# A change to a kernel

A Trainium2 kernel in raw Bass. Each change is traced through the code before it is run; then its result is given, and at the end why.

## The inputs

From the reference program:

~~~python
kernel_name = 'mk_gnn_preln_d2_gnn_r8_5d7da8'
~~~

The reference program's inputs, by name, type and shape:

~~~text
x: float32 [6250, 512]
src: int32 [100000]
dst: int32 [100000]
edge_attr_4: float32 [100000, 4]
edge_attr_8: float32 [100000, 8]
L0_gnn_W0: float32 [512, 512]
L0_gnn_b0: float32 [512]
L0_gnn_lw0: float32 [512, 512]
L0_gnn_lb0: float32 [512]
L0_gnn_g0: float32 [512]
L0_gnn_be0: float32 [512]
L0_gnn_W1: float32 [512, 512]
L0_gnn_b1: float32 [512]
L0_gnn_lw1: float32 [512, 512]
L0_gnn_lb1: float32 [512]
L0_gnn_g1: float32 [512]
L0_gnn_be1: float32 [512]
L0_gnn_pw: float32 [512, 512]
L0_gnn_pb: float32 [512]
L1_gnn_W_up0: float32 [128, 128]
L1_gnn_W_up1: float32 [128, 128]
L1_gnn_W_mlp1: float32 [8, 64]
L1_gnn_W_mlp2: float32 [64, 64]
L1_gnn_W_mlp3: float32 [64, 64]
L1_gnn_W_mlp4: float32 [64, 512]
L1_gnn_W_out0: float32 [256, 128]
L1_gnn_W_out1: float32 [256, 128]
~~~

## The kernel

This version passes the check below. Parts that the changes do not touch are left out, as marked.

~~~python
from contextlib import ExitStack
import concourse.bass as bass
from concourse import mybir
P = 128
N, D, E = 6250, 512, 100000
NW = (N + P - 1) // P
NPAD = NW * P
TAIL = N - (NW - 1) * P
NT = 784
NG = NT // 2
NB = 8
NF = 4
NU = 4
KC = D // P
HID = 64
RB = 8
EPS = 1e-5
SILU_2MOM = 1.679177
AVG = 10.0
ALU = mybir.AluOpType
ACT = mybir.ActivationFunctionType
F32 = mybir.dt.float32
BF16 = mybir.dt.bfloat16
F16 = mybir.dt.float16
I32 = mybir.dt.int32
X = mybir.AxisListType.X
def build(nc, a, out):
    with ExitStack() as ctx:
        def sb(name, shape, dt=F32):
            return ctx.enter_context(nc.sbuf_tensor(name, shape, dt))
        def sem(name):
            return ctx.enter_context(nc.semaphore(name))
        def dram(name, shape, dt=F32):
            return nc.dram_tensor(name, shape, dt).ap()
        hid_d = dram("hid_d", (NG, P, P))
        tab_d = [dram("tab0_d", (NPAD, 2 * D), F16), dram("tab1_d", (NPAD, 2 * D), F16)]
        r0_d = dram("r0_d", (NPAD, D))
        x1_d = dram("x1_d", (NPAD, D))
        up_d = dram("up_d", (NPAD, D))
        ext_d = dram("ext_d", (2, NG))
        rng_d = dram("rng_d", (NW, 2), I32)
        bank = [ctx.enter_context(nc.psum_tensor(f"bank{i}", [P, D], F32)) for i in range(8)]
        src_i = sb("src_i", [P, NT], I32)
        dst_f = sb("dst_f", [P, NT])
        y_t = sb("y_t", [P, NT * 4])
        ident = sb("ident", [P, P])
        iota = sb("iota", [P, P])
        iota_w = sb("iota_w", [P, P])
        zeros = sb("zeros", [P, D], BF16)
        eps = sb("eps", [P, 1])
        rdeg = sb("rdeg", [P, NW])
        dinv = sb("dinv", [P, NW])
        dinv2 = sb("dinv2", [P, NW])
        rng = sb("rng", [1, 2 * NW], I32)
        dup = sb("dup", [P, 2, NW])
        dse = sb("dse", [P, 2, NW])
        rse = sb("rse", [P, 2, NW])
        bound = sb("bound", [P, 2, 8])
        dense_w = sb("dense_w", [P, 5, KC, D])
        W = {k: dense_w[:, i, :, :] for i, k in enumerate(("W0", "lw0", "W1", "lw1", "pw"))}
# ... lines 61 to 68 left out
        ring_h = ring[:, :].bitcast(F16).rearrange("p (b k n) -> p b k n", b=NB, k=2)
        ring_u = ring[:, 0:NU * 2 * D].rearrange("p (b k n) -> p b k n", b=NU, k=2)
        early = [ring[:, i * NT:(i + 1) * NT] for i in range(5)]
        dst_i, hi_i, lo_i = (t.bitcast(I32) for t in early[0:3])
        hi_f, lo_f = early[3:5]
        dst_g = ring[0:NG // 4, 5 * NT:5 * NT + 1024].bitcast(I32)
# ... lines 75 to 95 left out
        tn = sb("tn", [P, 2, D])
        t32 = sb("t32", [P, 2, D])
        tout = sb("tout", [P, 2, 2 * D], F16)
# ... lines 99 to 104 left out
        idx = sb("idx", [P, NB, 2], I32)
# ... lines 106 to 109 left out
        AT = sb("AT", [P, 8, P])
# ... lines 111 to 127 left out
        def s(name):
            return sem(name)
# ... lines 130 to 132 left out
        s_cst, s_wz, s_wsc, s_rcol = s("constants_ready"), s("weights_zeroed"), s("weights_scaled"), s("ranges_ready")
# ... lines 134 to 139 left out
        x_in = [s(f"x_in{i}") for i in range(2)]
# ... lines 141 to 144 left out
        n_g, n_t32, n_hi = s("norm_times_g"), s("norm_table_f32"), s("norm_table_high")
        def peeled(eng, stages):
            depth = max(d for d, _ in stages)
            for w in range(depth + 1):
                for d, f in stages:
                    if w - d >= 0:
                        f(w - d)
            with eng.Fori(depth + 1, NW) as w:
                for d, f in stages:
                    f(w - d)
            for w in range(NW, NW + depth):
                for d, f in stages:
                    if w - d < NW:
                        f(w - d)
        def after(eng, sm, w, per=1):
            if isinstance(w, int):
                if w > 0:
                    eng.wait_ge(sm, w * per)
            else:
                eng.wait_ge(sm, w * per)
        def looped(eng, body, n):
            body(0)
            with eng.Fori(1, n) as i:
                body(i)
        def rows(t, w):
            return t[w * P:(w + 1) * P, :] if isinstance(w, int) else t[bass.ds(w * P, P), :]
        def col(t, w):
            return t[:, w:w + 1] if isinstance(w, int) else t[:, bass.ds(w, 1)]
        def window_range(eng, w):
            at = w * 2
            if isinstance(w, int):
                la, ha = rng[0:1, at:at + 1], rng[0:1, at + 1:at + 2]
            else:
                la, ha = rng[0:1, bass.ds(at, 1)], rng[0:1, bass.ds(w * 2 + 1, 1)]
            return eng.value_load(la, min_val=0, max_val=NG - 2), eng.value_load(ha, min_val=2, max_val=NG)
        def pick(eng, sel, lo, hi, body):
            if hi - lo == 1:
                body(lo)
                return
            mid = (lo + hi) // 2
            with eng.If(sel < mid):
                pick(eng, sel, lo, mid, body)
            with eng.Else():
                pick(eng, sel, mid, hi, body)
        def over_windows(eng, window):
            window(0)
            window(1)
            with eng.Fori(2, NW - 1) as w:
                window(w)
            window(NW - 1)
        block = ctx.enter_context(nc.Block())
        def gcn_sems(L):
            names = ("used", "onehot", "arrived", "sum_done", "agg_ready", "self_in", "self_high", "self_done",
                     "turned", "at_a", "at_b", "dense_done", "y_read", "relu_done", "r_stored", "tab_stored",
                     "stats", "std", "scale", "tn", "t32", "high", "tout", "r0_in", "xs_ready", "xs_turned", "xT_ready",
                     "proj_done", "x_in", "x1_ready", "x1_stored", "h_ready", "h_turned", "hT_ready", "up_done",
                     "up_ready", "up_stored")
            S = {k: s(f"gcn{L}_{k}") for k in names}
            S["got"] = [s(f"gcn{L}_gathered{k}") for k in range(NF)]
            return S
        G = [gcn_sems(0), gcn_sems(1)]
        w_bank = [[bank[2], bank[3]], [bank[7], bank[5]]]
        m_bank = [bank[4], bank[6]]
        M = {k: s("tp_" + k) for k in (
            "idx_ready", "w_done", "w13", "t2", "q0", "p2", "u_used", "w_read", "onehot", "seg_done",
            "sum_done", "mA", "mB", "turned", "mT_a", "mT_b", "o_done", "x1_in", "out_ready", "stored")}
        M["got"] = [s(f"tp_gathered{k}") for k in range(NU)]
        M["hid_in"] = [s(f"tp_hidden_in{k}") for k in range(2)]
        @block.sync
        def _(sp):
            for t, k in ((src_i[:, :], "src_t"), (dst_i, "dst_t"), (dst_g, "dst_g"), (y_t[:, :], "ea_t")):
                sp.dma_start(t, a[k]).then_inc(s_edge, 16)
            for k in bia:
                sp.dma_start(bia[k][:, :], a[k].rearrange("(a d) -> a d", a=1).broadcast_to([P, D])).then_inc(s_small, 16)
            sp.dma_start(wup[:, 0, :], a["W_up0"]).then_inc(s_small, 16)
            sp.dma_start(wup[:, 1, :], a["W_up1"]).then_inc(s_small, 16)
            sp.dma_start(wo[:, 0:2, :], a["W_out0"].rearrange("(c p) n -> p c n", p=P)).then_inc(s_small, 16)
            sp.dma_start(wo[:, 2:4, :], a["W_out1"].rearrange("(c p) n -> p c n", p=P)).then_inc(s_small, 16)
            sp.wait_ge(s_wz, 3)
            for t, k, n in ((w1, "W_mlp1", RB), (w2, "W_mlp2", HID), (w3, "W_mlp3", HID)):
                for h in range(2):
                    sp.dma_start(t[h * n:(h + 1) * n, h * HID:(h + 1) * HID], a[k]).then_inc(s_small, 16)
            for h in range(2):
                for c, f in enumerate((0, 2, 1, 3)):
                    sp.dma_start(w4[h * HID:(h + 1) * HID, c * P:(c + 1) * P],
                                 a["W_mlp4"][:, f * P:(f + 1) * P]).then_inc(s_small, 16)
# ... lines 231 to 240 left out
            def load_x(j):
                for b in range(2):
                    if not isinstance(j, int) or j > 0:
                        sp.wait_ge(n_h, j * 2 - 1 + b)
                    sp.dma_start(xin[:, b, :], a["x"][bass.ds((j * 2 + b) * P, P), :]).then_inc(x_in[b], 16)
            def store_table(j):
                for b in range(2):
                    sp.wait_ge(n_out, j * 2 + 1 + b)
                    sp.dma_start(tab_d[0][bass.ds((j * 2 + b) * P, P), :], tout[:, b, :]).then_inc(t_st[b], 16)
            load_x(0)
            with sp.Fori(0, NW // 2 - 1) as j:
                load_x(j + 1)
                store_table(j)
            sp.wait_ge(n_h, NW - 2)
            sp.dma_start(xin[0:TAIL, 0, :], a["x"][N - TAIL:N, :]).then_inc(x_in[0], 16)
            store_table(NW // 2 - 1)
            sp.wait_ge(n_out, NW)
            sp.dma_start(tab_d[0][(NW - 1) * P:, :], tout[:, 0, :]).then_inc(t_st[0], 16)
            sp.wait_ge(t_st[0], 16 * (NW // 2 + 1))
            sp.wait_ge(t_st[1], 16 * (NW // 2))
            for L in range(2):
                S = G[L]
                def self_rows(w, S=S, L=L):
                    after(sp, S["self_done"], w)
                    sp.dma_start(tw[:, :], rows(tab_d[L], w)).then_inc(S["self_in"], 16)
                def store_r(w, S=S):
                    sp.wait_ge(S["relu_done"], w + 1)
                    sp.dma_start(rows(r0_d, w), r[:, :]).then_inc(S["r_stored"], 16)
                def store_tab(w, S=S):
                    sp.wait_ge(S["tout"], w + 1)
                    sp.dma_start(rows(tab_d[1], w), tout[:, 0, :]).then_inc(S["tab_stored"], 16)
                def load_r0(w, S=S):
                    after(sp, S["xs_ready"], w)
                    sp.dma_start(r0w[:, :], rows(r0_d, w)).then_inc(S["r0_in"], 16)
                def load_x(w, S=S):
                    after(sp, S["x1_ready"], w)
                    if isinstance(w, int) and w == NW - 1:
                        sp.dma_start(xw[0:TAIL, :], a["x"][N - TAIL:N, :]).then_inc(S["x_in"], 16)
                    else:
                        sp.dma_start(xw[:, :], rows(a["x"], w)).then_inc(S["x_in"], 16)
                def store_x1(w, S=S):
                    sp.wait_ge(S["x1_ready"], w + 1)
                    sp.dma_start(rows(x1_d, w), x1[:, :]).then_inc(S["x1_stored"], 16)
                def store_up(w, S=S):
                    sp.wait_ge(S["up_ready"], w + 1)
                    sp.dma_start(rows(up_d, w), uo[:, :]).then_inc(S["up_stored"], 16)
                c = sp.alloc_register(f"sp_gcn{L}_count")
                sp.reg_mov(c, 1)
                def relay(w, S=S, c=c):
                    lo, hi = window_range(sp, w)
                    with sp.Fori(lo, hi) as g:
                        n = sp.snap(c)
                        def arrived(b):
                            sp.wait_ge(S["got"][b], sp.snap((n + (NF - 1)) // NF * 32))
                            sp.nop().then_inc(S["arrived"], 1)
                            sp.reg_add(c, c, 1)
                        pick(sp, sp.snap(n % NF), 0, NF, arrived)
                def load_ef(j):
                    for b in range(2):
                        if not isinstance(j, int) or j > 0:
                            sp.wait_ge(m1, j * 2 - 1 + b)
                        sp.dma_start(ef[:, b, :], a["ef_t"][:, bass.ds((j * 2 + b) * D, D)]).then_inc(ef_in[b], 16)
                def store_hid(j):
                    for b in range(2):
                        sp.wait_ge(a3, j * 2 + 1 + b)
                        sp.dma_start(hid_d[bass.ds((j * 2 + b) * 4, 4), :, :].rearrange("g p e -> p g e"),
                                     hC[:, b, :].rearrange("p (g e) -> p g e", g=4)).then_inc(hid_out[b], 16)
                if L == 0:
                    peeled(sp, [(0, relay), (0, load_ef), (0, self_rows), (4, store_hid), (3, store_r), (3, store_tab)])
                    sp.wait_ge(S["r_stored"], 16 * NW)
                    sp.wait_ge(S["tab_stored"], 16 * NW)
                else:
                    peeled(sp, [(0, relay), (0, self_rows), (2, load_r0), (5, store_x1), (4, load_x), (7, store_up)])
                    sp.wait_ge(S["x1_stored"], 16 * NW)
                    sp.wait_ge(S["up_stored"], 16 * NW)
            sp.wait_ge(hid_out[0], 16 * (NG // 8))
            sp.wait_ge(hid_out[1], 16 * (NG // 8))
            c = sp.alloc_register("sp_tp_count")
            sp.reg_mov(c, 1)
            def hidden(w):
                lo, hi = window_range(sp, w)
                with sp.Fori(lo, hi) as g:
                    n = sp.snap(c)
                    def load(b):
                        sp.wait_ge(M["w_done"], n)
                        sp.reg_add(c, c, 1)
                        sp.dma_start(hid[:, b, :], hid_d[bass.ds(g, 1), :, :].rearrange("g p e -> p (g e)")).then_inc(
                            M["hid_in"][b], 16)
                    pick(sp, sp.snap(n % 2), 0, 2, load)
            def load_x1(w):
                after(sp, M["out_ready"], w)
                sp.dma_start(xw[:, :], rows(x1_d, w)).then_inc(M["x1_in"], 16)
            def store_out(w):
                sp.wait_ge(M["out_ready"], w + 1)
                if isinstance(w, int) and w == NW - 1:
                    sp.dma_start(out[N - TAIL:N, :], x1[0:TAIL, :]).then_inc(M["stored"], 16)
                else:
                    sp.dma_start(rows(out, w), x1[:, :]).then_inc(M["stored"], 16)
            peeled(sp, [(0, hidden), (2, store_out), (1, load_x1)])
            sp.wait_ge(M["stored"], 16 * NW)
        @block.gpsimd
        def _(g_):
            g_.iota(iota_i[:, :], [[1, P]], base=0, channel_multiplier=0).then_inc(s_cst, 1)
            g_.iota(pid_i[:, :], [[1, 1]], base=0, channel_multiplier=1).then_inc(s_cst, 1)
            g_.iota(asc_i[:, :], [[1, NG]], base=1, channel_multiplier=0).then_inc(s_cst, 1)
            g_.iota(wlo_i[:, :], [[1, 1]], base=0, channel_multiplier=P).then_inc(s_cst, 1)
            g_.memset(eps[:, :], EPS).then_inc(s_cst, 1)
            g_.memset(zeros[:, :], 0.0).then_inc(s_cst, 1)
            g_.memset(w1[:, :], 0.0).then_inc(s_wz, 1)
            g_.memset(w2[:, :], 0.0).then_inc(s_wz, 1)
            g_.memset(w3[:, :], 0.0).then_inc(s_wz, 1)
            def norm_tiles(j, bs):
                for b in bs:
                    g_.wait_ge(n_t, j * 2 + 1 + b)
                    g_.tensor_tensor(tn[:, b, :], tn[:, b, :], bia["g0"][:, :], ALU.mult).then_inc(n_g, 1)
                for b in bs:
                    g_.wait_ge(n_hi, j * 2 + 1 + b)
                    g_.tensor_tensor(tout[:, b, D:], t32[:, b, :], tout[:, b, 0:D], ALU.subtract).then_inc(n_out, 1)
            looped(g_, lambda j: norm_tiles(j, (0, 1)), NW // 2)
            norm_tiles(NW // 2, (0,))
            def gathers(S, table, name, buffers, ring_v, idx_t, idx_by_pool):
                c = g_.alloc_register(f"pool_{name}_count")
                g_.reg_mov(c, 1)
                d = g_.alloc_register(f"pool_{name}_issued")
                g_.reg_mov(d, 0)
                def body(w):
                    lo, hi = window_range(g_, w)
                    with g_.Fori(lo, hi) as g:
                        n = g_.snap(c)
                        if idx_by_pool:
                            g_.wait_ge(S["u_used"], n)
                        else:
                            g_.wait_ge(S["onehot"], n)
                            g_.reg_add(c, c, 1)
                            g_.wait_ge(S["arrived"], n)
                            g_.reg_add(d, d, 1)
                        def gather(b):
                            if idx_by_pool:
                                g_.tensor_copy(idx_t[:, b, :], src_i[:, bass.ds(g * 2, 2)]).then_inc(S["idx_ready"], 1)
                                g_.wait_ge(S["idx_ready"], c)
                                g_.reg_add(c, c, 1)
                            for k in range(2):
                                g_.indirect_dma_start(ring_v[:, b, k, :], None, table,
                                                      bass.IndirectOffsetOnAxis(idx_t[:, b, k:k + 1], 0)).then_inc(S["got"][b % len(S["got"])], 16)
                        pick(g_, g_.snap(n % buffers), 0, buffers, gather)
                peeled(g_, [(0, body)])
            g_.wait_ge(s_edge, 64)
            g_.wait_ge(s_rld, 16)
            g_.wait_ge(t_st[0], 16 * (NW // 2 + 1))
            g_.wait_ge(t_st[1], 16 * (NW // 2))
            gathers(G[0], tab_d[0], "gcn0", NB, ring_h, idx, False)
            g_.wait_ge(G[0]["tab_stored"], 16 * NW)
            gathers(G[1], tab_d[1], "gcn1", NB, ring_h, idx, False)
            g_.wait_ge(G[1]["up_stored"], 16 * NW)
            gathers(M, up_d, "tp", NU, ring_u, idx, True)
        @block.scalar
        def _(ac):
            ac.wait_ge(s_small, 16 * (len(bia) + 4 + 6 + 8))
            ac.mul(w1[:, :], w1[:, :], RB ** -0.5)
            for t in (w2, w3):
                ac.mul(t[:, :], t[:, :], SILU_2MOM * HID ** -0.5)
            ac.mul(w4[:, 0:3 * P], w4[:, 0:3 * P], SILU_2MOM * HID ** -0.5)
            ac.mul(w4[:, 3 * P:], w4[:, 3 * P:], SILU_2MOM * HID ** -0.5 * 3 ** -0.5)
            ac.mul(wup[:, :, :], wup[:, :, :], P ** -0.5)
            ac.mul(wo[:, :, :], wo[:, :, :], (2 * P) ** -0.5 / AVG)
            ac.drain()
            ac.nop().then_inc(s_wsc, 1)
            ac.wait_ge(deg_ready, 1)
            ac.activation(rdeg[:, :], rdeg[:, :], ACT.Sqrt).then_inc(deg_sq, 1)
            def norm_tiles(base, j, bs):
                for b in bs:
                    ac.wait_ge(n_st1, base + 1 + b)
                    ac.activation(mv[:, b, 2:3], mv[:, b, 1:2], ACT.Sqrt, bias=eps[:, 0:1]).then_inc(n_sd1, 1)
                for b in bs:
                    ac.wait_ge(n_rs1, base + 1 + b)
                    ac.activation(hrel[:, b, :], xin[:, b, :], ACT.Relu, bias=mv[:, b, 4:5],
                                  scale=mv[:, b, 3:4]).then_inc(n_h, 1)
                for b in bs:
                    ac.wait_ge(n_st2, base + 1 + b)
                    ac.activation(mv[:, b, 2:3], mv[:, b, 1:2], ACT.Sqrt, bias=eps[:, 0:1]).then_inc(n_sd2, 1)
                for b in bs:
                    ac.wait_ge(n_rs2, base + 1 + b)
                    ac.activation(tn[:, b, :], hrel[:, b, :], ACT.Identity, bias=mv[:, b, 4:5],
                                  scale=mv[:, b, 3:4]).then_inc(n_t, 1)
                for b in bs:
                    ac.wait_ge(n_t32, base + 1 + b)
                    after(ac, t_st[b], j, 16)
                    ac.copy(tout[:, b, 0:D], t32[:, b, :]).then_inc(n_hi, 1)
            looped(ac, lambda j: norm_tiles(j * 2, j, (0, 1)), NW // 2)
            norm_tiles(NW - 1, NW // 2, (0,))
            ac.wait_ge(s_rld, 16)
            for L in range(2):
                S = G[L]
                def self_high(w, S=S, L=L):
                    ac.wait_ge(S["self_in"], (w + 1) * 16)
                    after(ac, S["self_done"], w)
                    ac.mul(hw0[:, :], tw[:, 0:D], col(rse[:, L, :], w)).then_inc(S["self_high"], 1)
                def aggregate(w, S=S, L=L):
                    ac.wait_ge(S["sum_done"], w + 1)
                    after(ac, S["turned"], w)
                    ac.mul(agg[:, :], bank[0][:, :], col(dse[:, L, :], w)).then_inc(S["agg_ready"], 1)
                def copy_at(w, S=S):
                    ac.wait_ge(S["turned"], w + 1)
                    after(ac, S["dense_done"], w)
                    ac.copy(AT[:, 0:4, :], bank[1][:, :].rearrange("p (c n) -> p c n", c=4)).then_inc(S["at_a"], 1)
                def relu_r(w, S=S, L=L):
                    ac.wait_ge(S["y_read"], w + 1)
                    if L == 0:
                        after(ac, S["r_stored"], w, 16)
                    else:
                        after(ac, S["xs_ready"], w)
                    ac.activation(r[:, :], yb[:, :], ACT.Relu).then_inc(S["relu_done"], 1)
                def std(w, S=S):
                    ac.wait_ge(S["stats"], w + 1)
                    ac.activation(mv[:, 0, 2:3], mv[:, 0, 1:2], ACT.Sqrt, bias=eps[:, 0:1]).then_inc(S["std"], 1)
                def scaled(w, S=S):
                    ac.wait_ge(S["scale"], w + 1)
                    ac.activation(tn[:, 0, :], r[:, :], ACT.Identity, bias=mv[:, 0, 4:5],
                                  scale=mv[:, 0, 3:4]).then_inc(S["tn"], 1)
                def high(w, S=S):
                    ac.wait_ge(S["t32"], w + 1)
                    after(ac, S["tab_stored"], w, 16)
                    ac.copy(tout[:, 0, 0:D], t32[:, 0, :]).then_inc(S["high"], 1)
                def copy_xT(w, S=S):
                    ac.wait_ge(S["xs_turned"], w + 1)
                    after(ac, S["proj_done"], w)
                    ac.copy(xT[:, :, :], bank[4][:, :].rearrange("p (c n) -> p c n", c=4)).then_inc(S["xT_ready"], 1)
                def relu_h(w, S=S):
                    ac.wait_ge(S["scale"], w + 1)
                    after(ac, S["h_turned"], w)
                    ac.activation(hrel[:, 0, :], x1[:, :], ACT.Relu, bias=mv[:, 0, 4:5],
                                  scale=mv[:, 0, 3:4]).then_inc(S["h_ready"], 1)
                def copy_hT(w, S=S):
                    ac.wait_ge(S["h_turned"], w + 1)
                    after(ac, S["up_done"], w)
                    ac.copy(hT[:, :, :], bank[6][:, :].rearrange("p (c n) -> p c n", c=4)).then_inc(S["hT_ready"], 1)
                def up_out(w, S=S):
                    ac.wait_ge(S["up_done"], w + 1)
                    after(ac, S["up_stored"], w, 16)
                    ac.copy(uo[:, :], bank[7][:, :]).then_inc(S["up_ready"], 1)
                def act1(j):
                    for b in range(2):
                        ac.wait_ge(m1, j * 2 + 1 + b)
                        if not isinstance(j, int) or j > 0:
                            ac.wait_ge(m2, j * 2 - 1 + b)
                        ac.activation(hA[:, b, :], bank[4 + b][:, :], ACT.Silu).then_inc(a1, 1)
                def act2(j):
                    for b in range(2):
                        ac.wait_ge(m2, j * 2 + 1 + b)
                        if not isinstance(j, int) or j > 0:
                            ac.wait_ge(m3, j * 2 - 1 + b)
                        ac.activation(hB[:, b, :], bank[6 + b][:, :], ACT.Silu).then_inc(a2, 1)
                def act3(j):
                    for b in range(2):
                        after(ac, hid_out[b], j, 16)
                        ac.wait_ge(m3, j * 2 + 1 + b)
                        ac.activation(hC[:, b, :], bank[4 + b][:, :], ACT.Silu).then_inc(a3, 1)
# ... lines 498 to 510 left out
            def weigh(g):
                n = ac.snap(c)
                def pair(u):
# ... lines 514 to 516 left out
                    ac.drain()
                    ac.wait_ge(M["got"][u], ac.snap((n + (NU - 1)) // NU * 32))
                    for k in range(2):
                        ins = ac.mul(q0[:, b, k, :], ring_u[:, u, k, P:2 * P], yg[:, b, 4 * k + 1:4 * k + 2])
                    ins.then_inc(M["q0"], 1)
                    ac.wait_ge(M["w_done"], n + 2)
                    ac.wait_ge(M["u_used"], n + (NU - 1))
                    for k in range(2):
                        ins = ac.mul(w13[:, k, :], w_bank[k][0][:, 0:2 * P], yg[:, b, 4 * k:4 * k + 1])
# ... lines 526 to 535 left out
            def first_pair(w):
                lo, hi = window_range(ac, w)
                ac.reg_mov(lo_r, lo)
                ac.reg_mov(hi_r, hi)
                weigh(lo)
            def rest(w):
                with ac.Fori(ac.snap(lo_r) + 1, ac.snap(hi_r)) as g:
                    weigh(g)
            def keep_a(w):
                ac.wait_ge(M["sum_done"], w + 1)
                after(ac, M["turned"], w)
                ac.copy(mA[:, :], bank[0][:, :]).then_inc(M["mA"], 1)
            def copy_mT(w):
                ac.wait_ge(M["turned"], w + 1)
                after(ac, M["o_done"], w)
                ac.copy(mT[:, 0:4, :], bank[4][:, :].rearrange("p (c n) -> p c n", c=4)).then_inc(M["mT_a"], 1)
            def window(w):
                rest(w)
                if not isinstance(w, int) or w < NW - 1:
                    first_pair(w + 1)
                keep_a(w)
                copy_mT(w)
            first_pair(0)
            over_windows(ac, window)
        @block.vector
        def _(ve):
            ve.wait_ge(s_edge, 64)
            ve.tensor_scalar(hi_i[:, :], dst_i[:, :], 7, None, ALU.arith_shift_right)
            ve.tensor_scalar(lo_i[:, :], dst_i[:, :], 127, None, ALU.bitwise_and)
            ve.tensor_copy(dst_f[:, :], dst_i[:, :])
            for h in range(2):
                dg = dst_g[:, :].rearrange("p (q e) -> p q e", q=4)
                ve.tensor_reduce(ext[:, h, :], dg, X, ALU.min if h == 0 else ALU.max)
            ve.drain()
            ve.nop().then_inc(s_gext, 1)
            ve.tensor_copy(hi_f[:, :], hi_i[:, :])
            ve.tensor_copy(lo_f[:, :], lo_i[:, :])
            ve.wait_ge(s_cst, 6)
            ve.tensor_copy(iota[:, :], iota_i[:, :])
            ve.tensor_copy(pid[:, :], pid_i[:, :])
            ve.tensor_copy(asc[:, :], asc_i[:, :])
            ve.tensor_copy(wlo[:, :], wlo_i[:, :])
            ve.drain()
            ve.tensor_scalar(ident[:, :], iota[:, :], pid[:, 0:1], None, ALU.is_equal)
            ve.wait_ge(s_small, 16 * (len(bia) + 4 + 6 + 8))
            ve.tensor_tensor(bia["b0"][:, :], bia["b0"][:, :], bia["lb0"][:, :], ALU.add)
            ve.tensor_tensor(bia["b1"][:, :], bia["b1"][:, :], bia["lb1"][:, :], ALU.add)
            ve.wait_ge(s_extld, 16)
            ve.tensor_scalar(rcol[:, 4:5], wlo[:, :], float(P), None, ALU.add)
            ve.tensor_scalar(rtmp[:, :], asc[:, :], -1.0, float(NG + 1), ALU.mult, ALU.add)
            ve.drain()
            ve.scalar_tensor_tensor(out=rtmp2[:, :], in0=extb[:, 1, :], scalar=wlo[:, 0:1], in1=rtmp[:, :],
                                    op0=ALU.is_ge, op1=ALU.mult)
# ... lines 589 to 628 left out
            ve.wait_ge(deg_sum, 1)
            ve.tensor_scalar(rdeg[:, :], bank[6][:, 0:NW], 1.0, None, ALU.add).then_inc(deg_ready, 1)
            ve.wait_ge(deg_sq, 1)
            ve.reciprocal(dinv[:, :], rdeg[:, :])
# ... lines 633 to 638 left out
            ve.drain()
            ve.nop().then_inc(deg_ready, 1)
            def stats(src, b):
                ve.bn_stats(st[:, b, :], src)
                ve.drain()
                return ve.bn_aggr(mv[:, b, 0:2], st[:, b, :])
            def scale(b, dcol=None):
                ve.reciprocal(mv[:, b, 3:4], mv[:, b, 2:3])
                ve.drain()
                if dcol is not None:
                    ve.tensor_tensor(mv[:, b, 3:4], mv[:, b, 3:4], dcol, ALU.mult)
                    ve.drain()
                return ve.scalar_tensor_tensor(out=mv[:, b, 4:5], in0=mv[:, b, 0:1], scalar=-1.0, in1=mv[:, b, 3:4],
                                               op0=ALU.mult, op1=ALU.mult)
            def affine(b, dst, g, be, dcol):
                ve.tensor_tensor(tn[:, b, :], tn[:, b, :], g[:, :], ALU.mult)
                ve.drain()
                return ve.scalar_tensor_tensor(out=dst, in0=be[:, :], scalar=dcol, in1=tn[:, b, :],
                                               op0=ALU.mult, op1=ALU.add)
            def norm_tiles(base, j, bs):
                for b in bs:
                    ve.wait_ge(x_in[b], (j + 1) * 16)
                    stats(xin[:, b, :], b).then_inc(n_st1, 1)
                for b in bs:
                    ve.wait_ge(n_sd1, base + 1 + b)
                    scale(b).then_inc(n_rs1, 1)
                for b in bs:
                    ve.wait_ge(n_h, base + 1 + b)
                    stats(hrel[:, b, :], b).then_inc(n_st2, 1)
                for b in bs:
                    ve.wait_ge(n_sd2, base + 1 + b)
                    scale(b, col(dup[:, 0, :], base + b)).then_inc(n_rs2, 1)
                for b in bs:
                    ve.wait_ge(n_g, base + 1 + b)
                    if not isinstance(j, int) or j > 0:
                        ve.wait_ge(n_out, base - 1 + b)
                    ve.scalar_tensor_tensor(out=t32[:, b, :], in0=bia["be0"][:, :], scalar=col(dup[:, 0, :], base + b),
                                            in1=tn[:, b, :], op0=ALU.mult, op1=ALU.add).then_inc(n_t32, 1)
            looped(ve, lambda j: norm_tiles(j * 2, j, (0, 1)), NW // 2)
            norm_tiles(NW - 1, NW // 2, (0,))
            ve.wait_ge(s_rld, 16)
            for L in range(2):
                S = G[L]
                c = ve.alloc_register(f"dve_gcn{L}_count")
                ve.reg_mov(c, 1)
                ve.tensor_copy(iota_w[:, :], iota[:, :])
                def onehots(w, S=S, c=c):
                    lo, hi = window_range(ve, w)
                    ve.drain()
                    with ve.Fori(lo, hi) as g:
                        n = ve.snap(c)
                        ve.wait_ge(S["used"], n)
                        ve.tensor_copy(idx[:, bass.ds(n % NB, 1), :].rearrange("p b k -> p (b k)"),
                                       src_i[:, bass.ds(g * 2, 2)])
                        ve.tensor_tensor(ohp[:, bass.ds(n % NB, 1), :, :].rearrange("p b k e -> p (b k) e"),
                                         iota_w[:, :].unsqueeze(1).broadcast_to([P, 2, P]),
                                         dst_f[:, bass.ds(g * 2, 2)].unsqueeze(2).broadcast_to([P, 2, P]),
                                         ALU.is_equal).then_inc(S["onehot"], 1)
                        ve.reg_add(c, c, 1)
                    ve.drain()
                    ve.tensor_scalar(iota_w[:, :], iota_w[:, :], float(P), None, ALU.add)
                def self_rows(w, S=S, L=L):
                    ve.wait_ge(S["self_high"], w + 1)
                    after(ve, S["turned"], w)
                    ve.scalar_tensor_tensor(out=hw[:, :], in0=tw[:, D:], scalar=col(rse[:, L, :], w), in1=hw0[:, :],
                                            op0=ALU.mult, op1=ALU.add)
                    ve.drain()
                    ve.wait_ge(S["agg_ready"], w + 1)
                    ve.scalar_tensor_tensor(out=agg[:, :], in0=hw[:, :], scalar=col(dinv2, w), in1=agg[:, :],
                                            op0=ALU.mult, op1=ALU.add).then_inc(S["self_done"], 1)
                def copy_at(w, S=S):
                    ve.wait_ge(S["turned"], w + 1)
                    after(ve, S["dense_done"], w)
                    ve.tensor_copy(AT[:, 4:8, :], bank[2][:, :].rearrange("p (c n) -> p c n", c=4)).then_inc(S["at_b"], 1)
                def add_bias(w, S=S, L=L):
                    ve.wait_ge(S["dense_done"], w + 1)
                    after(ve, S["relu_done"], w)
                    ve.tensor_tensor(yb[:, :], bank[3][:, :], bia["b0" if L == 0 else "b1"][:, :],
                                     ALU.add).then_inc(S["y_read"], 1)
                def second_norm(w, S=S):
                    ve.wait_ge(S["relu_done"], w + 1)
                    stats(r[:, :], 0).then_inc(S["stats"], 1)
                    ve.wait_ge(S["std"], w + 1)
                    scale(0, col(dup[:, 1, :], w)).then_inc(S["scale"], 1)
                    ve.wait_ge(S["tn"], w + 1)
                    affine(0, t32[:, 0, :], bia["g1"], bia["be1"], col(dup[:, 1, :], w)).then_inc(S["t32"], 1)
                    ve.wait_ge(S["high"], w + 1)
                    ve.tensor_tensor(tout[:, 0, D:], t32[:, 0, :], tout[:, 0, 0:D], ALU.subtract).then_inc(S["tout"], 1)
                def project_in(w, S=S):
                    ve.wait_ge(S["relu_done"], w + 1)
                    ve.wait_ge(S["r0_in"], (w + 1) * 16)
                    after(ve, S["xs_turned"], w)
                    ve.tensor_tensor(xs[:, :], r[:, :], r0w[:, :], ALU.add).then_inc(S["xs_ready"], 1)
                def residual(w, S=S):
                    ve.wait_ge(S["x_in"], (w + 1) * 16)
                    ve.wait_ge(S["proj_done"], w + 1)
                    after(ve, S["x1_stored"], w, 16)
                    after(ve, S["h_ready"], w)
                    ve.tensor_tensor(x1[:, :], bank[5][:, :], bia["pb"][:, :], ALU.add)
                    ve.drain()
                    ve.tensor_tensor(x1[:, :], x1[:, :], xw[:, :], ALU.add).then_inc(S["x1_ready"], 1)
                    ve.drain()
                    stats(x1[:, :], 0).then_inc(S["stats"], 1)
                    ve.wait_ge(S["std"], w + 1)
                    scale(0).then_inc(S["scale"], 1)
                if L == 0:
                    peeled(ve, [(0, onehots), (2, copy_at), (1, self_rows), (3, add_bias), (3, second_norm)])
# ... lines 746 to 790 left out
            def first_pair(w):
                lo, hi = window_range(ve, w)
                ve.reg_mov(lo_r, lo)
                ve.reg_mov(hi_r, hi)
                messages(lo)
            def rest(w):
                with ve.Fori(ve.snap(lo_r) + 1, ve.snap(hi_r)) as g:
                    messages(g)
                ve.drain()
                ve.tensor_scalar(iota_w[:, :], iota_w[:, :], float(P), None, ALU.add)
                ve.drain()
            def keep_b(w):
                ve.wait_ge(M["sum_done"], w + 1)
                after(ve, M["turned"], w)
                ve.tensor_copy(mB[:, :], bank[1][:, :]).then_inc(M["mB"], 1)
            def copy_mT(w):
                ve.wait_ge(M["turned"], w + 1)
                after(ve, M["o_done"], w)
                ve.tensor_copy(mT[:, 4:8, :], m_bank[1][:, :].rearrange("p (c n) -> p c n", c=4)).then_inc(M["mT_b"], 1)
            def finish(w):
                ve.wait_ge(M["x1_in"], (w + 1) * 16)
                ve.wait_ge(M["o_done"], w + 1)
                after(ve, M["stored"], w, 16)
                ve.tensor_tensor(x1[:, 0:P], xw[:, 0:P], bank[6][:, 0:P], ALU.add)
                ve.tensor_tensor(x1[:, P:].rearrange("p (v m) -> p v m", m=3), xw[:, P:].rearrange("p (v m) -> p v m", m=3),
                                 bank[6][:, P:].rearrange("p (m v) -> p v m", m=3), ALU.add).then_inc(M["out_ready"], 1)
            def window(w):
                rest(w)
                if not isinstance(w, int) or w > 0:
                    finish(w - 1)
                if not isinstance(w, int) or w < NW - 1:
                    first_pair(w + 1)
                keep_b(w)
                copy_mT(w)
# ... lines 825 to 829 left out
        def _(pe):
            pe.wait_ge(s_wsc, 1)
            def touch(t, n, start):
                return pe.matmul(t, zeros[:, 0:P], zeros[:, 0:n], start=start, stop=not start, skip_group_check=True)
            def degrees(j, b):
                pe.wait_ge(oh_rdy, j * 2 + 1 + b)
                for t in range(8):
                    ins = pe.matmul(bank[6][:, 0:NW], ohl[:, b, t, :], ohh[:, b, t, :], start=False, stop=False,
                                    skip_group_check=True)
                ins.then_inc(oh_used, 1)
            def histogram(j):
                degrees(j, 0)
                degrees(j, 1)
            touch(bank[6][:, 0:NW], NW, True)
            looped(pe, histogram, NT // 16)
            touch(bank[6][:, 0:NW], NW, False).then_inc(deg_sum, 1)
            pe.wait_ge(s_big, 16 * len(W))
            pe.wait_ge(deg_ready, 1)
            pe.wait_ge(s_rld, 16)
            for L in range(2):
                S = G[L]
                WC, WL = (W["W0"], W["lw0"]) if L == 0 else (W["W1"], W["lw1"])
                c = pe.alloc_register(f"pe_gcn{L}_count")
                pe.reg_mov(c, 1)
                pe.nop().then_inc(S["used"], NB)
                pe.nop().then_inc(S["arrived"], NF)
                def edge_sum(w, S=S, c=c):
                    lo, hi = window_range(pe, w)
                    after(pe, S["agg_ready"], w)
                    touch(bank[0][:, :], D, True)
                    with pe.Fori(lo, hi) as g:
                        n = pe.snap(c)
                        pe.wait_ge(S["arrived"], n + NF)
                        at = pe.snap(n % NB * 2)
                        for k in range(2):
                            for h in range(2):
                                ins = pe.matmul(bank[0][:, :], ohp_k[:, bass.ds(at + k, 1), :].rearrange("p b n -> p (b n)"),
                                                ring_k[:, bass.ds((at + k) * 2 + h, 1), :].rearrange("p b n -> p (b n)"),
                                                start=False, stop=False, skip_group_check=True)
                        ins.then_inc(S["used"], 1)
                        pe.reg_add(c, c, 1)
                    touch(bank[0][:, :], D, False).then_inc(S["sum_done"], 1)
                def turn(w, S=S):
                    pe.wait_ge(S["self_done"], w + 1)
                    after(pe, S["at_a"], w)
                    after(pe, S["at_b"], w)
                    for i in range(8):
                        sr = (agg if i < 4 else hw)[:, (i % 4) * P:(i % 4 + 1) * P]
                        ins = pe.transpose(bank[1 + i // 4][:, (i % 4) * P:(i % 4 + 1) * P], sr, ident[:, :])
                    ins.then_inc(S["turned"], 1)
                def dense(w, S=S, WC=WC, WL=WL):
                    pe.wait_ge(S["at_a"], w + 1)
                    pe.wait_ge(S["at_b"], w + 1)
                    after(pe, S["y_read"], w)
                    for i in range(8):
                        ins = pe.matmul(bank[3][:, :], AT[:, i, :], (WC if i < 4 else WL)[:, i % 4, :],
                                        start=(i == 0), stop=(i == 7))
                    ins.then_inc(S["dense_done"], 1)
                def turn_xs(w, S=S):
                    pe.wait_ge(S["xs_ready"], w + 1)
                    after(pe, S["xT_ready"], w)
                    for i in range(4):
                        ins = pe.transpose(bank[4][:, i * P:(i + 1) * P], xs[:, i * P:(i + 1) * P], ident[:, :])
                    ins.then_inc(S["xs_turned"], 1)
                def project(w, S=S):
                    pe.wait_ge(S["xT_ready"], w + 1)
                    after(pe, S["x1_ready"], w)
                    for i in range(4):
                        ins = pe.matmul(bank[5][:, :], xT[:, i, :], W["pw"][:, i, :], start=(i == 0), stop=(i == 3))
                    ins.then_inc(S["proj_done"], 1)
                def turn_h(w, S=S):
                    pe.wait_ge(S["h_ready"], w + 1)
                    after(pe, S["hT_ready"], w)
                    for i in range(4):
                        sr = hrel[:, 0, 0:P] if i == 0 else hrel[:, 0, P:].rearrange("p (u m) -> p m u", m=3)[:, i - 1, :]
                        ins = pe.transpose(bank[6][:, i * P:(i + 1) * P], sr, ident[:, :])
                    ins.then_inc(S["h_turned"], 1)
                def up(w, S=S):
                    pe.wait_ge(S["hT_ready"], w + 1)
                    after(pe, S["up_ready"], w)
                    for i in range(4):
                        ins = pe.matmul(bank[7][:, i * P:(i + 1) * P], hT[:, i, :], wup[:, min(i, 1), :], start=True, stop=True)
                    ins.then_inc(S["up_done"], 1)
                def layer1(j):
                    for b in range(2):
# ... lines 915 to 920 left out
                def layer2(j):
                    for b in range(2):
                        pe.wait_ge(a1, j * 2 + 1 + b)
                        if not isinstance(j, int) or j > 0:
                            pe.wait_ge(a2, j * 2 - 1 + b)
                        pe.matmul(bank[6 + b][:, :], w2[:, :], hA[:, b, :], start=True, stop=True).then_inc(m2, 1)
# ... lines 927 to 986 left out
            def weights_ahead():
                n = pe.snap(c)
                def step(b):
                    edge_weights(n, b)
                    sum_pair(n - 1, 1 - b)
                pick(pe, pe.snap(n % 2), 0, 2, step)
                pe.reg_add(c, c, 1)
            def window(w):
                lo, hi = window_range(pe, w)
                after(pe, M["mA"], w)
                after(pe, M["mB"], w)
                touch(bank[0][:, :], D, True)
                touch(bank[1][:, :], D, True)
                if not isinstance(w, int) or w > 0:
                    turn_m(w - 1)
                with pe.Fori(lo + 1, hi) as g:
                    weights_ahead()
                if not isinstance(w, int) or w > 0:
                    out_product(w - 1)
                if not isinstance(w, int) or w < NW - 1:
                    weights_ahead()
                else:
                    n = pe.snap(c)
                    pick(pe, pe.snap(n % 2), 0, 2, lambda b: sum_pair(n - 1, 1 - b))
                touch(bank[0][:, :], D, False)
                touch(bank[1][:, :], D, False).then_inc(M["sum_done"], 1)
# ... lines 1013 to 1017 left out
_SHORT = {"W0": "L0_gnn_W0", "b0": "L0_gnn_b0", "lb0": "L0_gnn_lb0", "g0": "L0_gnn_g0", "be0": "L0_gnn_be0",
# ... lines 1019 to 1022 left out
def kernel(**inputs):
# ... lines 1024 to 1041 left out
    for name, v in laid.items():
        v = _np.ascontiguousarray(v)
        arrays[f"in_{name}_dram"] = v
        args[name] = nc.dram_tensor(f"in_{name}_dram", v.shape, _mybir.dt.from_np(v.dtype), kind="ExternalInput").ap()
    out = nc.dram_tensor("out_0_dram", (N, D), _mybir.dt.float32, kind="ExternalOutput").ap()
# ... lines 1047 to 1050 left out
~~~

## The check

Each version is built for the chip and then run in the instruction-level simulator with its race detector on. The run must end, and the outputs must be finite and agree with the reference within bounds. A version can fail by a data race, a semaphore race, a deadlock, NaN or inf, wrong values, a read of memory that it has not written, or a refusal by the build. The simulator fills memory that was never written with NaN and refuses most reads of bytes that still belong to an earlier tile. The race detector takes semaphore waits and drains, with what follows from them, as order. Queue order serves between TensorE's matmuls and transposes, except in the row-tile case below; on another engine it does not order a compute instruction's write after an earlier compute instruction's read, whatever the distance. It also counts as data races, when nothing orders them, two engines on one PSUM bank and 32-partition quadrant, reads included; two matmuls from different row tiles of one tiling mode into one bank and quadrant; and two Pool instructions in which different Q7 cores both read or both write the same 16 partitions, the cores being counted from each operand's start partition. A wait on an engine's compute instruction covers its earlier compute instructions. Most reads of SBUF or PSUM bytes last written under another tensor's name are refused, padding included.

## Change 1, to the kernel above

~~~diff
--- before.py
+++ after.py
@@ -9,7 +9,6 @@
 NT = 784
 NG = NT // 2
 NB = 8
-NF = 4
 NU = 4
 KC = D // P
 HID = 64
@@ -40,7 +39,7 @@
         ext_d = dram("ext_d", (2, NG))
         rng_d = dram("rng_d", (NW, 2), I32)
         bank = [ctx.enter_context(nc.psum_tensor(f"bank{i}", [P, D], F32)) for i in range(8)]
-        src_i = sb("src_i", [P, NT], I32)
+        src_i = sb("src_i", [P, NT + 2], I32)
         dst_f = sb("dst_f", [P, NT])
         y_t = sb("y_t", [P, NT * 4])
         ident = sb("ident", [P, P])
@@ -194,13 +193,15 @@
             window(NW - 1)
         block = ctx.enter_context(nc.Block())
         def gcn_sems(L):
-            names = ("used", "onehot", "arrived", "sum_done", "agg_ready", "self_in", "self_high", "self_done",
-                     "turned", "at_a", "at_b", "dense_done", "y_read", "relu_done", "r_stored", "tab_stored",
-                     "stats", "std", "scale", "tn", "t32", "high", "tout", "r0_in", "xs_ready", "xs_turned", "xT_ready",
-                     "proj_done", "x_in", "x1_ready", "x1_stored", "h_ready", "h_turned", "hT_ready", "up_done",
-                     "up_ready", "up_stored")
+            names = ("used", "idx_ready", "onehot", "arrived", "sum_done", "agg_ready", "self_in", "self_high",
+                     "self_done", "turned", "at_a", "at_b", "dense_done", "y_read", "relu_done", "stats", "std", "scale")
+            if L == 0:
+                names += ("r_stored", "tab_stored", "tn", "t32", "high", "tout")
+            else:
+                names += ("r0_in", "xs_ready", "xs_turned", "xT_ready", "proj_done", "x_in", "x1_ready", "x1_stored",
+                          "h_ready", "h_turned", "hT_ready", "up_done", "up_ready", "up_stored")
             S = {k: s(f"gcn{L}_{k}") for k in names}
-            S["got"] = [s(f"gcn{L}_gathered{k}") for k in range(NF)]
+            S["got"] = [s(f"gcn{L}_gathered{k}") for k in range(NB)]
             return S
         G = [gcn_sems(0), gcn_sems(1)]
         w_bank = [[bank[2], bank[3]], [bank[7], bank[5]]]
@@ -212,7 +213,7 @@
         M["hid_in"] = [s(f"tp_hidden_in{k}") for k in range(2)]
         @block.sync
         def _(sp):
-            for t, k in ((src_i[:, :], "src_t"), (dst_i, "dst_t"), (dst_g, "dst_g"), (y_t[:, :], "ea_t")):
+            for t, k in ((src_i[:, 0:NT], "src_t"), (dst_i, "dst_t"), (dst_g, "dst_g"), (y_t[:, :], "ea_t")):
                 sp.dma_start(t, a[k]).then_inc(s_edge, 16)
             for k in bia:
                 sp.dma_start(bia[k][:, :], a[k].rearrange("(a d) -> a d", a=1).broadcast_to([P, D])).then_inc(s_small, 16)
@@ -291,10 +292,10 @@
                     with sp.Fori(lo, hi) as g:
                         n = sp.snap(c)
                         def arrived(b):
-                            sp.wait_ge(S["got"][b], sp.snap((n + (NF - 1)) // NF * 32))
+                            sp.wait_ge(S["got"][b], sp.snap((n + (NB - 1)) // NB * 32))
                             sp.nop().then_inc(S["arrived"], 1)
                             sp.reg_add(c, c, 1)
-                        pick(sp, sp.snap(n % NF), 0, NF, arrived)
+                        pick(sp, sp.snap(n % NB), 0, NB, arrived)
                 def load_ef(j):
                     for b in range(2):
                         if not isinstance(j, int) or j > 0:
@@ -346,6 +347,7 @@
             g_.iota(wlo_i[:, :], [[1, 1]], base=0, channel_multiplier=P).then_inc(s_cst, 1)
             g_.memset(eps[:, :], EPS).then_inc(s_cst, 1)
             g_.memset(zeros[:, :], 0.0).then_inc(s_cst, 1)
+            g_.memset(src_i[:, NT:], 0).then_inc(s_cst, 1)
             g_.memset(w1[:, :], 0.0).then_inc(s_wz, 1)
             g_.memset(w2[:, :], 0.0).then_inc(s_wz, 1)
             g_.memset(w3[:, :], 0.0).then_inc(s_wz, 1)
@@ -358,41 +360,67 @@
                     g_.tensor_tensor(tout[:, b, D:], t32[:, b, :], tout[:, b, 0:D], ALU.subtract).then_inc(n_out, 1)
             looped(g_, lambda j: norm_tiles(j, (0, 1)), NW // 2)
             norm_tiles(NW // 2, (0,))
-            def gathers(S, table, name, buffers, ring_v, idx_t, idx_by_pool):
+            def gathers(S, table, name, buffers, ring_v, idx_t):
                 c = g_.alloc_register(f"pool_{name}_count")
                 g_.reg_mov(c, 1)
-                d = g_.alloc_register(f"pool_{name}_issued")
-                g_.reg_mov(d, 0)
                 def body(w):
                     lo, hi = window_range(g_, w)
                     with g_.Fori(lo, hi) as g:
                         n = g_.snap(c)
-                        if idx_by_pool:
-                            g_.wait_ge(S["u_used"], n)
-                        else:
-                            g_.wait_ge(S["onehot"], n)
+                        g_.wait_ge(S["u_used"], n)
+                        def gather(b):
+                            g_.tensor_copy(idx_t[:, b, :], src_i[:, bass.ds(g * 2, 2)]).then_inc(S["idx_ready"], 1)
+                            g_.wait_ge(S["idx_ready"], c)
                             g_.reg_add(c, c, 1)
-                            g_.wait_ge(S["arrived"], n)
-                            g_.reg_add(d, d, 1)
-                        def gather(b):
-                            if idx_by_pool:
-                                g_.tensor_copy(idx_t[:, b, :], src_i[:, bass.ds(g * 2, 2)]).then_inc(S["idx_ready"], 1)
-                                g_.wait_ge(S["idx_ready"], c)
-                                g_.reg_add(c, c, 1)
                             for k in range(2):
                                 g_.indirect_dma_start(ring_v[:, b, k, :], None, table,
-                                                      bass.IndirectOffsetOnAxis(idx_t[:, b, k:k + 1], 0)).then_inc(S["got"][b % len(S["got"])], 16)
+                                                      bass.IndirectOffsetOnAxis(idx_t[:, b, k:k + 1], 0)).then_inc(S["got"][b], 16)
                         pick(g_, g_.snap(n % buffers), 0, buffers, gather)
                 peeled(g_, [(0, body)])
+            def gathers_ahead(S, table, name):
+                c = g_.alloc_register(f"pool_{name}_count")
+                g_.reg_mov(c, 1)
+                d = g_.alloc_register(f"pool_{name}_copied")
+                g_.reg_mov(d, 0)
+                def body(w):
+                    lo, hi = window_range(g_, w)
+                    n = g_.snap(c)
+                    slot, first = g_.snap(n % NB), g_.snap(lo * 2)
+                    if not isinstance(w, int) or w > 0:
+                        last = g_.snap(d)
+                        g_.wait_ge(S["idx_ready"], last)
+                    g_.reg_add(d, d, 1)
+                    g_.wait_ge(S["used"], n)
+                    g_.tensor_copy(idx[:, bass.ds(slot, 1), :].rearrange("p b k -> p (b k)"),
+                                   src_i[:, bass.ds(first, 2)]).then_inc(S["idx_ready"], 1)
+                    with g_.Fori(lo, hi) as g:
+                        n = g_.snap(c)
+                        copied, following, ahead = g_.snap(d), g_.snap(n + 1), g_.snap(g * 2 + 2)
+                        def gather(b):
+                            def row(k):
+                                g_.indirect_dma_start(ring_h[:, b, k, :], None, table,
+                                                      bass.IndirectOffsetOnAxis(idx[:, b, k:k + 1], 0)).then_inc(S["got"][b], 16)
+                            g_.wait_ge(S["idx_ready"], copied)
+                            g_.reg_add(d, d, 1)
+                            row(0)
+                            g_.wait_ge(S["used"], following)
+                            g_.reg_add(c, c, 1)
+                            g_.tensor_copy(idx[:, (b + 1) % NB, :], src_i[:, bass.ds(ahead, 2)]).then_inc(S["idx_ready"], 1)
+                            row(1)
+                        pick(g_, g_.snap(n % NB), 0, NB, gather)
+                peeled(g_, [(0, body)])
+                last = g_.snap(d)
+                g_.wait_ge(S["idx_ready"], last)
+                g_.nop().then_inc(S["idx_ready"], 1)
             g_.wait_ge(s_edge, 64)
             g_.wait_ge(s_rld, 16)
             g_.wait_ge(t_st[0], 16 * (NW // 2 + 1))
             g_.wait_ge(t_st[1], 16 * (NW // 2))
-            gathers(G[0], tab_d[0], "gcn0", NB, ring_h, idx, False)
+            gathers_ahead(G[0], tab_d[0], "gcn0")
             g_.wait_ge(G[0]["tab_stored"], 16 * NW)
-            gathers(G[1], tab_d[1], "gcn1", NB, ring_h, idx, False)
+            gathers_ahead(G[1], tab_d[1], "gcn1")
             g_.wait_ge(G[1]["up_stored"], 16 * NW)
-            gathers(M, up_d, "tp", NU, ring_u, idx, True)
+            gathers(M, up_d, "tp", NU, ring_u, idx)
         @block.scalar
         def _(ac):
             ac.wait_ge(s_small, 16 * (len(bia) + 4 + 6 + 8))
@@ -570,7 +598,7 @@
             ve.nop().then_inc(s_gext, 1)
             ve.tensor_copy(hi_f[:, :], hi_i[:, :])
             ve.tensor_copy(lo_f[:, :], lo_i[:, :])
-            ve.wait_ge(s_cst, 6)
+            ve.wait_ge(s_cst, 7)
             ve.tensor_copy(iota[:, :], iota_i[:, :])
             ve.tensor_copy(pid[:, :], pid_i[:, :])
             ve.tensor_copy(asc[:, :], asc_i[:, :])
@@ -688,8 +716,6 @@
                     with ve.Fori(lo, hi) as g:
                         n = ve.snap(c)
                         ve.wait_ge(S["used"], n)
-                        ve.tensor_copy(idx[:, bass.ds(n % NB, 1), :].rearrange("p b k -> p (b k)"),
-                                       src_i[:, bass.ds(g * 2, 2)])
                         ve.tensor_tensor(ohp[:, bass.ds(n % NB, 1), :, :].rearrange("p b k e -> p (b k) e"),
                                          iota_w[:, :].unsqueeze(1).broadcast_to([P, 2, P]),
                                          dst_f[:, bass.ds(g * 2, 2)].unsqueeze(2).broadcast_to([P, 2, P]),
@@ -852,14 +878,14 @@
                 c = pe.alloc_register(f"pe_gcn{L}_count")
                 pe.reg_mov(c, 1)
                 pe.nop().then_inc(S["used"], NB)
-                pe.nop().then_inc(S["arrived"], NF)
                 def edge_sum(w, S=S, c=c):
                     lo, hi = window_range(pe, w)
                     after(pe, S["agg_ready"], w)
                     touch(bank[0][:, :], D, True)
                     with pe.Fori(lo, hi) as g:
                         n = pe.snap(c)
-                        pe.wait_ge(S["arrived"], n + NF)
+                        pe.wait_ge(S["arrived"], n)
+                        pe.wait_ge(S["onehot"], n)
                         at = pe.snap(n % NB * 2)
                         for k in range(2):
                             for h in range(2):
~~~

### Trace

1. Hunks in order.
- `NF` is removed.
- `src_i` grows to `[P, NT + 2]` (columns 784, 785 are new).
- `gcn_sems`: adds `idx_ready`, splits names by layer, `got` grows from 4 to 8.
- SP loads `src_t` into `src_i[:, 0:NT]`.
- `relay` uses `NB` for slot and count.
- Pool memsets `src_i[:, NT:]`, a seventh increment of `s_cst`.
- `gathers` keeps the `tp` path; new `gathers_ahead` writes `idx` on Pool, using `used`, `idx_ready`, `got`, registers `c`, `d`.
- DVE waits `s_cst` >= 7.
- DVE's `idx` copy in `onehots` is removed.
- PE: the preload of `arrived` is removed; `edge_sum` waits `arrived` >= n and `onehot` >= n.

2. Semaphore names. Per layer the old count is 37 + 4 = 41; the new is 18 + 6 + 8 = 32 and 18 + 14 + 8 = 40, so the total falls. The closures look names up only when called. SP's L == 0 list uses `relu_done`, `r_stored`, `tout`, `tab_stored`, `self_*`, all present. DVE's L == 0 list uses `tn`, `t32`, `high`, present. `relu_r` picks `r_stored` or `xs_ready` by layer. The ACT and PE stage lists and DVE's L == 1 list are left out.

3. Padding of `src_i`. With hi <= NG = 392, g reaches 391 and `ahead` = 784, so columns 784..785 are read, inside the tensor and written under the name `src_i` by the memset. Is the memset ordered before that Pool read? DVE waits `s_cst` >= 7, then in the norm tiles increments `n_t32`; ACT increments `n_hi`; Pool waits `n_hi` before `gathers_ahead`. That chain orders it. All seven increments come from Pool, so 7 names the last one.

4. `relay` and `got`. Pair n uses slot n % 8 and adds 32. n = 1: slot 1, wait (1+7)//8·32 = 32. n = 8: slot 0, 15//8·32 = 32. n = 9: slot 1, 64. Can pair 9's increments fill pair 1's wait? Pair 9's `row(0)` follows trip 8's `used` >= 9, which needs PE to finish pair 1, after `arrived` >= 1, after SP's wait. One gather pair is in flight per semaphore.

5. PE waits. `arrived` starts at 0 and SP adds one per pair, so >= n means pair n landed. The removed Pool wait on `onehot` is replaced by PE's direct wait, which orders the `ohp` read. `ring_h` slot reuse: row(0) and row(1) of pair n follow `used` >= n, meaning pair n-8 was consumed.

6. `idx_ready` against `d`, window 0 with m pairs. Head: d = 1, copy A into slot 1 gives 1. Trip 1: `copied` = 1, wait, d = 2, look-ahead copy into slot 2 gives 2. Trip m: wait m, d = m+1, copy gives m+1. Window 1 head: `last` = m+1, wait, d = m+2, copy of `lo*2` into slot (m+1) % 8, the slot of the stale look-ahead. That write-after-write is closed by the wait on `last`. The first trip waits m+2. Counts agree, and every gather reads an index whose copy it waited for.

7. Write of `idx` after a DMA read. The copy in trip n overwrites slot (n+1) % 8, read by the gathers of pair n-7. `g_.wait_ge(S["used"], following)` needs n+1 = 8 + (n-7), so PE finished pair n-7, after `arrived` >= n-7, after `got`. `row(1)` of pair n reads slot n % 8, a different slot from the copy beside it. The head copy waits `used` >= n likewise.

8. Deadlock. Trip n needs PE to finish pair n-7, whose gathers were issued seven trips earlier. PE pair n needs `onehot` >= n; DVE needs `used` >= n, pair n-8. At the last trip T Pool waits `used` >= T+1, and `used` ends at T+8. No cycle forms; Pool no longer depends on DVE's progress, which loosens the old graph. `row(1)` of pair n is held until pair n-7 is consumed, which PE can do without pair n.

9. Neighbouring Pool instructions on the same partitions. Consecutive copies both read `src_i` and write `idx`, starting at partition 0, so core k handles partitions 16k..16k+15 in each; no two different cores meet. Each copy is also waited on before the next one: trip n+1 waits `copied` before its own copy. The register-offset output `idx[:, bass.ds(slot, 1), :]` is int32 in SBUF, legal for Pool. Values below 6250 copy exactly.

10. Do increments of `idx_ready` stay ordered with waits? Each increment follows a Pool wait for the previous value. The tail `g_.nop().then_inc(S["idx_ready"], 1)` follows `wait_ge(last)`, which is met only after the last copy completed. The Trainium skill, "PSUM — Partial Sum Buffer", warns that a nop increment is no completion signal; here the explicit wait precedes it and no printed line waits on the extra value.

11. Layer boundaries. Layer 1's head copy writes slot 1 with `G[1]["used"]` >= 1, met by PE's preload of 8, issued after PE's layer-0 waits on `G[0]["arrived"]`; Pool also waits `tab_stored` >= 16·49, downstream of every `sum_done`. The tail wait orders the last look-ahead write. The `tp` gathers write `idx` slots 0..3 after `up_stored`, downstream of layer 1's sums.

12. Removed waits. Pool formerly waited `onehot` >= 1, which put the first gather into `ring` after DVE's early work. `ring` aliases `dst_i`, `hi_f`, `lo_f`, `dst_g`. DVE's early reads precede its drain and `deg_ready`, and its norm-tile increments; Pool waits `n_hi` and `t_st`, which follow `n_t32`. A wait on `n_t32` covers earlier DVE instructions. PE's histogram ends in `deg_sum`, which DVE waits before the norm tiles. degree_onehots is partly left out.

13. Registers and snaps. `gathers_ahead` uses two registers per call like the old path and adds snaps `slot`, `first`, `last`, `copied`, `following`, `ahead`. Each is snapped before `reg_add` changes `c` or `d`, and outside `pick`, so all eight branches see the same value. The Trainium skill does not say how many registers Pool has. Bounds: `first` <= 780 and `ahead` <= 784 with width 2 fit 786 columns, with g < 392.

14. Weighing. No fault appears in the printed lines. The riskiest new access is the look-ahead write to `idx[:, (b + 1) % NB, :]` over a slot earlier gathers read, closed by `g_.wait_ge(S["used"], following)`; the overrun read is closed by the memset and the `s_cst` chain. Residual risk lies in register use and bound checks at build, and in semaphore ordering of the tail nop. The forecast is that it passes.

Verdict before the run: it passes the check (chance of passing: 66 in 100).

### Result

The version passed the check.

## Why change 1 passed

A near version failed with a data race:

~~~text
RaceCondition: Single-core race (core 0)
WRITE(idx) without proper synchronization with prior op WRITE(idx) which is Pool instruction #284, but this WRITE is only synchronized with Pool instructions through #281.
Prior Instruction I-2775 :  PL TensorCopy out=[dt.int32@idx_set+4:[[16, 128], [1, 2]]] in=[dt.int32@src_i_set:R[Pool_tmp_2782][[786, 128], [1, 2]]]  update:S[gcn0_idx_ready]++1
Current Instruction I-2970 :  PL TensorCopy out=[dt.int32@idx_set:R[Pool_tmp_2983][[16, 128], [1, 2]]] in=[dt.int32@src_i_set:R[Pool_tmp_2975][[786, 128], [1, 2]]]  update:S[gcn0_idx_ready]++1
~~~

From that version to this one:

~~~diff
--- before.py
+++ after.py
@@ -386,24 +386,31 @@
                     lo, hi = window_range(g_, w)
                     n = g_.snap(c)
+                    slot, first = g_.snap(n % NB), g_.snap(lo * 2)
+                    if not isinstance(w, int) or w > 0:
+                        last = g_.snap(d)
+                        g_.wait_ge(S["idx_ready"], last)
+                    g_.reg_add(d, d, 1)
                     g_.wait_ge(S["used"], n)
-                    g_.tensor_copy(idx[:, bass.ds(n % NB, 1), :].rearrange("p b k -> p (b k)"),
-                                   src_i[:, bass.ds(lo * 2, 2)]).then_inc(S["idx_ready"], 1)
-                    g_.reg_add(d, d, 1)
+                    g_.tensor_copy(idx[:, bass.ds(slot, 1), :].rearrange("p b k -> p (b k)"),
+                                   src_i[:, bass.ds(first, 2)]).then_inc(S["idx_ready"], 1)
                     with g_.Fori(lo, hi) as g:
                         n = g_.snap(c)
-                        g_.wait_ge(S["used"], n)
-                        g_.wait_ge(S["idx_ready"], g_.snap(d))
+                        copied, following, ahead = g_.snap(d), g_.snap(n + 1), g_.snap(g * 2 + 2)
                         def gather(b):
                             def row(k):
                                 g_.indirect_dma_start(ring_h[:, b, k, :], None, table,
                                                       bass.IndirectOffsetOnAxis(idx[:, b, k:k + 1], 0)).then_inc(S["got"][b], 16)
+                            g_.wait_ge(S["idx_ready"], copied)
+                            g_.reg_add(d, d, 1)
                             row(0)
-                            g_.wait_ge(S["used"], n + 1)
-                            g_.tensor_copy(idx[:, (b + 1) % NB, :], src_i[:, bass.ds(g * 2 + 2, 2)]).then_inc(S["idx_ready"], 1)
+                            g_.wait_ge(S["used"], following)
+                            g_.reg_add(c, c, 1)
+                            g_.tensor_copy(idx[:, (b + 1) % NB, :], src_i[:, bass.ds(ahead, 2)]).then_inc(S["idx_ready"], 1)
                             row(1)
-                            g_.reg_add(c, c, 1)
-                            g_.reg_add(d, d, 1)
                         pick(g_, g_.snap(n % NB), 0, NB, gather)
                 peeled(g_, [(0, body)])
+                last = g_.snap(d)
+                g_.wait_ge(S["idx_ready"], last)
+                g_.nop().then_inc(S["idx_ready"], 1)
             g_.wait_ge(s_edge, 64)
             g_.wait_ge(s_rld, 16)
~~~

The weakest place is the boundary between windows in `gathers_ahead`. The last trip of a window issues a look-ahead `g_.tensor_copy(idx[:, (b + 1) % NB, :], ...)`, and the next window's head copy writes that same slot, `n % NB`, with the columns at `lo * 2`. The deciding rule is the check's: it takes semaphore waits and drains, with what follows from them, as order, and among compute instructions it gives queue order only between TensorE's matmuls and transposes, the row-tile case excepted. The message applies it to two Pool writes of `idx`.

In the near version the head copy waited only on `S["used"]`, which follows PE and says nothing about the look-ahead copy. The message shows this pair: I-2775 writes the static slot `idx_set+4` (elements 4 and 5 of the 16-element row, slot 2), the form of the look-ahead copy, and I-2970 writes at a register offset, the form of a head copy, synchronized through #281 while the prior write is #284.

This version adds `last = g_.snap(d)` and `g_.wait_ge(S["idx_ready"], last)` for `w > 0`. After the m pairs of window 0 `d` = m+1, which `idx_ready` reaches only when the look-ahead copy completes. The wait after `peeled` does the same for the final look-ahead copy; no run shows it alone (not run). Whether the unordered pair would land out of order on a chip is not settled by these runs.

The trace in hindsight. Step 6 decided it: it found the stale look-ahead and the head copy on one slot, (m+1) % 8, closed by the wait on `last`, the pair in the near version's message. Recounts hold: 41 against 32 and 40 semaphores, `ahead` = 784, `got` values 32, 32, 64, `used` ending at T+8. One clause of step 8 is false as written: Pool still depends on DVE's progress, since it waits on `used`, which PE raises only after its wait on `onehot`. Only the direct wait is gone, and the finding of no cycle stands. The result settles step 13's doubts on registers and bounds and step 14's on the tail `nop`, for the build and simulator only. Steps 2 and 12 rested partly on left-out lines: the stage lists and degree_onehots.

To carry over. When a loop on Pool copies one slot ahead and the next outer trip rewrites that slot, check that the rewrite follows a wait on the look-ahead copy's own semaphore, or on a later Pool compute instruction's, or an explicit drain on Pool; a wait on the consumer's count does not cover a copy whose completion the consumer's own waits do not show.
